# A change to a kernel

A Trainium2 kernel in Tile. Each change is traced through the code before it is run; then its result is given, and at the end why.

## The inputs

The reference program's inputs, by name, type and shape:

~~~text
L0_attn_inputs: float32 [16, 256, 128]
L0_attn_Wq: float32 [128, 32]
L0_attn_Wk: float32 [128, 32]
L0_attn_Wvdown: float32 [128, 32]
L0_attn_Wvup: float32 [32, 128]
L0_ffn_w_gate: int32 [384, 128]
L0_ffn_w_up: int32 [384, 128]
L0_ffn_w_down: int32 [128, 384]
L1_attn_Wq: float32 [4, 128, 128]
L1_attn_Wk: float32 [4, 128, 128]
L1_attn_Wv: float32 [4, 128, 128]
L1_attn_Wo: float32 [4, 128, 128]
L1_attn_bo: float32 [4, 128]
L1_attn_ln1_g: float32 [4, 128]
L1_attn_ln1_b: float32 [4, 128]
L1_attn_W1: float32 [4, 128, 512]
L1_attn_b1: float32 [4, 512]
L1_attn_W2: float32 [4, 512, 128]
L1_attn_b2: float32 [4, 128]
L1_attn_ln2_g: float32 [4, 128]
L1_attn_ln2_b: float32 [4, 128]
L1_ffn_phi: float32 [128, 64, 32]
L1_ffn_W: float32 [64, 128, 128]
L1_ffn_b: float32 [64, 128]
L2_attn_Wq: float32 [128, 128]
L2_attn_Wk: float32 [128, 128]
L2_attn_Wv: float32 [128, 128]
L2_attn_Wo: float32 [128, 128]
L2_ffn_w1: float32 [128, 512]
L2_ffn_b1: float32 [512]
L2_ffn_w2: float32 [512, 128]
L2_ffn_b2: float32 [128]
L3_attn_in_proj_w: float32 [128, 512]
L3_attn_conv_w: float32 [256, 4]
L3_attn_conv_b: float32 [256]
L3_attn_B_proj_w: float32 [128, 1024]
L3_attn_C_proj_w: float32 [128, 1024]
L3_attn_dt_bias: float32 [16]
L3_attn_A_log: float32 [16]
L3_attn_D_param: float32 [16]
L3_attn_out_proj_w: float32 [256, 128]
L3_attn_resid_mix_m: float32 [2, 128]
L3_attn_mamba_scale: float32 [128]
L3_attn_m_fc_w: float32 [128, 512]
L3_attn_m_proj_w: float32 [512, 128]
L3_attn_m_mlp_scale: float32 [128]
L3_attn_resid_mix_a: float32 [2, 128]
L3_attn_q_w: float32 [128, 128]
L3_attn_k_w: float32 [128, 32]
L3_attn_v_w: float32 [128, 32]
L3_attn_o_w: float32 [128, 128]
L3_attn_q_gain: float32 [16]
L3_attn_attn_scale: float32 [128]
L3_attn_a_fc_w: float32 [128, 512]
L3_attn_a_proj_w: float32 [512, 128]
L3_attn_a_mlp_scale: float32 [128]
L3_ffn_gate_w: float32 [128, 8]
L3_ffn_w1: float32 [8, 128, 512]
L3_ffn_w2: float32 [8, 512, 128]
~~~

## The kernel

This version passes the check below. Parts that the changes do not touch are left out, as marked.

~~~python
import math
from contextlib import ExitStack, contextmanager
import numpy as np
import concourse.bass as bass
import concourse.tile as tile
from concourse import mybir
from concourse._compat import with_exitstack
F32 = mybir.dt.float32
I32 = mybir.dt.int32
BF16 = mybir.dt.bfloat16
AF = mybir.ActivationFunctionType
ALU = mybir.AluOpType
AX = mybir.AxisListType
PSUM = bass.MemoryType.PSUM
NB, SEQ, P, D = 16, 256, 128, 128
NG, NT, GT = 8, 4, 512
BANKS = {"mm": 2, "s": 2, "o": 2, "t": 2}
MAMBA_BANKS = {"s": 6, "o": 2, "mm": "s", "t": "s"}
LAST_BANKS = {"s": 5, "sum": 2, "xin": 1, "mm": "s", "t": "s"}
ONE_RING = {"s": 8, "mm": "s", "t": "s"}
RING_BANKS = {"s": 7, "o": 1, "mm": "s", "t": "s"}
NEG = -(2.0**100)
SCAN_HEADS = [8 * c + 2 * j + u for c in range(2) for u in range(2) for j in range(4)]
LN_EPS = 1e-5
RMS_EPS = float(np.finfo(np.float32).eps)
class Pack:
    def __init__(self):
        self.parts, self.at, self.n = [], {}, 0
    def add(self, name, a):
        a = np.asarray(a)
        a = a.reshape(a.shape[0], -1)
        self.at[name] = (self.n, a.shape[1])
        self.n += a.shape[1]
        self.parts.append(a)
    def array(self):
        return np.ascontiguousarray(np.concatenate(self.parts, axis=1))
def rows_to_partitions(w):
    w = np.asarray(w)
    return w.reshape(-1, P, w.shape[1]).transpose(1, 0, 2)
def heads_padded(w):
    out = np.zeros((D, 4, 32), w.dtype)
    out[:, :, :16] = w.reshape(D, 4, 16)
    return out.reshape(D, 128)
def constants():
# ... lines 45 to 52 left out
    c.add("iota", np.tile((p % 64).astype(f), (P, 1)))
# ... lines 54 to 62 left out
    for name, fn in (("cos", np.cos), ("sin", np.sin)):
        c.add(name, np.tile(fn(ang).astype(f).reshape(2, P, 4).transpose(1, 0, 2), (1, 2, 1)))
    return c
def attention_constants():
    p = np.arange(P) % 32
    c = Pack()
    c.add("sel", ((p[:, None] < 12) & (p[:, None] % 4 == np.arange(4)[None, :])).astype(np.float32))
    c.add("rows", np.tile((p[:, None] < 12).astype(np.float32), (1, P)))
    return c
# ... lines 72 to 141 left out
def idle(n):
    for _ in range(n):
        yield
def bc(ap, axis, n):
    ap = ap.unsqueeze(axis)
    shape = list(ap.shape)
    shape[axis] = n
    return ap.to_broadcast(shape)
class Ctx:
    def __init__(self, tc, const, work, psum):
        self.tc, self.nc = tc, tc.nc
        self.c, self.work, self.psum = const, work, psum
        self.turn = 0
        self.banks = {}
        self.cb = {}
    def t(self, shape, tag, bufs=None, pool=None, dt=F32):
        return (pool or self.work).tile(list(shape), dt, tag=tag, name=tag, bufs=bufs)
    def ps(self, tag):
        if isinstance(self.banks[tag], str):
            tag = self.banks[tag]
        return self.psum.tile([P, 512], F32, tag=tag, name="ps_" + tag, bufs=self.banks[tag])
    def interleave(self, steps, depth, lead, order=1):
        steps, active = list(steps), []
        leads = [lead] * len(steps) if isinstance(lead, int) else list(lead)
        while steps or active:
            if steps and len(active) < depth and (not active or active[-1][1] >= active[-1][2]):
                active.append([steps.pop(0), 0, leads.pop(0)])
            for a in active[::order]:
                a[1] += 1
                if next(a[0], self) is self:
                    active.remove(a)
    def copy(self, out, in_):
        self.turn += 1
        if self.turn % 2:
            self.nc.vector.tensor_copy(out, in_)
        else:
            self.nc.scalar.copy(out, in_)
    def rsqrt(self, out, in_, scale, eps):
        n = int(np.prod(in_.shape[1:]))
        g = self.nc.gpsimd
        g.tensor_scalar(out, in_, scale, eps, ALU.mult, ALU.add)
        g.tensor_tensor(out, out, self.mhalf[:, :n], ALU.pow)
    def stats(self, src, kept=""):
        v = self.nc.vector
        bufs = 1 if kept else 6
        st = self.t([P, NT, 6], "ln_st", 3)
        mv = self.t([P, NT, 2], "ln_mv" + kept, bufs)
        for k in range(NT):
            v.bn_stats(out=st[:, k, :], in_=src[:, k, :])
        for k in range(NT):
            v.bn_aggr(out=mv[:, k, :], in_=st[:, k, :])
        rs = self.t([P, NT], "ln_rs" + kept, bufs)
        self.rsqrt(rs, mv[:, :, 1], 1.0, LN_EPS)
        return mv, rs
    def normed(self, out, src, mv, rs):
        for k in range(NT):
            self.nc.vector.tensor_scalar(
                out[:, k, :], src[:, k, :], mv[:, k, 0:1], rs[:, k : k + 1], ALU.subtract, ALU.mult
            )
    def stats_nb(self, src, kept=None):
        mv, rs = self.stats(src)
        g = self.nc.gpsimd
        nb, to = kept or (self.t([P, NT], "ln_nb", 6), rs)
        g.tensor_scalar(nb, mv[:, :, 0], -1.0, None, ALU.mult)
        g.tensor_tensor(nb, nb, rs, ALU.mult)
        if kept:
            g.tensor_copy(to, rs)
        return nb, to
    def normed_act(self, out, src, nb, rs):
        for t in range(NT):
            self.nc.scalar.activation(
                out[:, t, :], src[:, t, :], AF.Identity, bias=nb[:, t : t + 1], scale=rs[:, t : t + 1]
            )
    def norm_to(self, out, src, wait=1):
        mv, rs = self.stats(src)
        for _ in range(wait):
            yield
        self.normed(out, src, mv, rs)
    def norm(self, src, tag, bufs=2, wait=1):
        out = self.t([P, NT, D], tag, bufs)
        yield from self.norm_to(out, src, wait)
        return out
    def residual(self, x, y, wait=1):
        n = yield from self.norm(y, "ln_y", 2, wait)
        self.nc.gpsimd.tensor_tensor(x, x, n, ALU.add)
    def rmsnorm(self, src, tag, bufs=2, wait=0):
# ... lines 228 to 239 left out
    def transposed_ps(self, src, cols=slice(0, D)):
        out = self.ps("t")
        n = cols.stop - cols.start
        for k in range(NT):
            self.nc.tensor.transpose(out[:n, k * P : (k + 1) * P], src[:, k, cols], self.c["ident"])
        return out
    def transposed(self, src, tag, bufs=2, cols=slice(0, D)):
        n = cols.stop - cols.start
        ps = self.transposed_ps(src, cols)
        out = self.t([n, GT], tag, bufs)
        self.copy(out, ps[:n, :])
        return out
    def mm(self, out, lhsT, rhs, start=True, stop=True):
        self.nc.tensor.matmul(out, lhsT=lhsT, rhs=rhs, start=start, stop=stop, skip_group_check=True)
    def tokens_ps(self, xT, w):
        out = self.ps("mm").rearrange("p (t d) -> p t d", t=NT)
        xs = [xT] if len(xT.shape) == 2 else [xT[:, k, :] for k in range(xT.shape[1])]
        ws = [w] if len(w.shape) == 2 else [w[:, k, :] for k in range(w.shape[1])]
        for k in range(NT):
            for j, (a, b) in enumerate(zip(xs, ws, strict=True)):
                self.mm(out[:, k, :], a[:, k * P : (k + 1) * P], b, j == 0, j == len(xs) - 1)
        return out
    def tokens(self, xT, w, tag, bufs=2):
        ps = self.tokens_ps(xT, w)
        out = self.t([P, NT, D], tag, bufs)
        self.copy(out, ps)
        return out
    def attention_pools(self):
# ... lines 268 to 279 left out
        with self.tc.tile_pool(name="att", bufs=1) as pool:
            got = self.load(pool, "att")
            nc.vector.tensor_copy(self.sel, got["sel"])
            for n, a in (("ident", self.c["ident"]), ("negmask", self.c["negmask"]), ("rows", got["rows"])):
                nc.vector.tensor_copy(self.cb[n], a)
    def variants(self, src, tag):
        nc, mask = self.nc, self.c["head8"]
        out = self.t([P, 4, GT], tag, 2)
        for v in (0, 1):
            nc.scalar.activation(out[:, v, :], src, AF.Copy, scale=mask[:, v : v + 1])
        nc.gpsimd.tensor_tensor(out[:, 2:4, :], bc(src, 1, 2), bc(mask[:, 2:4], 2, GT), ALU.mult)
        return out
    def values_put(self, g, v, src):
        to = self.vm[g % 2][:, :, v, :].rearrange("p t (r n) -> p t r n", r=4)
        lo = 16 * (v % 2)
        self.nc.scalar.copy(to[:, :, :, lo : lo + 8], src)
    def turns(self, items, kinds=None):
        now = 0
        items = [[item[0], 0, item[1], item[2] if len(item) > 2 else None] for item in items]
        while items:
            order = items[:]
            if kinds:
                order.sort(key=lambda item: kinds[now % 2].index(item[3]))
            for item in order:
                for _ in range(min(3, now - item[0] + 1 - item[1])):
                    item[1] += 1
                    item[3] = next(item[2], self)
                    if item[3] is self:
                        items.remove(item)
                        break
            now += 1
    def attention_stage(self, head, early, first, tail, beside=iter(())):
        got = [{} for _ in range(NG)]
        heads = [head(g, got[g]) for g in range(NG)]
        for _ in range(first):
            next(heads[0])
        self.attention_pools()
        for _ in heads[0]:
            pass
        def batch(g, b):
            yield from self.attention(g, b, got[g])
            if b == 1:
                yield from tail(g, got[g]["yT"])
        items = [(12 * g + 6 * b, batch(g, b), "by query") for g in range(NG) for b in range(2)]
        items = items[::-1] + [(12 * g - early, heads[g]) for g in range(1, NG)] + [(9, beside)]
        with self.tc.manual_schedule():
            self.turns(items, ([None, "by query", "values", "by key"], ["values", "by key", None, "by query"]))
    def attention(self, g, b, got):
        nc, v_ = self.nc, self.nc.vector
# ... lines 329 to 335 left out
        for i in range(3):
            t, q, keys, vs = (0, q0, q0, slice(0, 4)) if i == 0 else (1, q1, both, slice(2 * i - 2, 2 * i))
            ss = [self.ps("s") for _ in rows]
            n = vs.stop - vs.start
# ... lines 340 to 356 left out
        tp = self.ps("mm")
# ... lines 358 to 365 left out
        for i in range(3):
# ... lines 367 to 376 left out
            if i < 2:
                at, n = e.rearrange("p r (v t n) -> p r v t n", v=2, t=2)[:, :, :, 0, :], 2
            else:
                at, n = e.rearrange("p r (v n) -> p r v n", v=4), 4
            nc.gpsimd.affine_select(
                at, at, [[0, 4], [0, n], [1, P]], ALU.is_ge, 0.0, base=0, channel_multiplier=-1
            )
            es.append(e)
            if i < 2:
                yield
# ... lines 387 to 395 left out
        for v in range(4):
# ... lines 397 to 400 left out
            if v % 2:
                yield "values" if v == 1 else None
        oT = self.t([P, GT], "at_oT", 1)
        nc.scalar.copy(oT, o)
        yield
        tp = self.ps("mm")
        for j in range(4):
            nc.tensor.transpose(tp[:, j * P : (j + 1) * P], oT[:, j * P : (j + 1) * P], self.c["ident"])
        yield from idle(2)
        y = self.t([P, 2, 4, 2, 2, 8], "at_y", 2)
        tp = tp.rearrange("p (w t r u n) -> p w t r u n", w=2, t=2, r=4, u=2)
        rec = self.t([P, 2, 2, 4, 2], "at_rec", 2)
        v_.reciprocal(rec, tp[:, :, :, :, :, 8])
        for w in range(2):
            v_.tensor_tensor(y[:, :, :, w], tp[:, w, :, :, :, 0:8], bc(rec[:, w], 4, 8), ALU.mult)
        yield
        tp = self.ps("mm")
        for t in range(2):
            at = y[:, t].rearrange("p r w u n -> p (r w u n)")
# ... lines 420 to 424 left out
    def blocks_transposed(self, e, n, tag):
        tp = self.ps("t")
        for j in range(n):
            self.nc.tensor.transpose(tp[:, j * P : (j + 1) * P], e[:, j * P : (j + 1) * P], self.c["ident"])
        out = self.t([P, 512], tag, 3)
        self.nc.vector.tensor_copy(out[:, : n * P], tp[:, : n * P])
        return out
    def mlp_hidden(self, xT, w1, func, b1=None, bufs=2):
        out = self.t([P, 4, GT], "mlp_h", bufs)
        for f in range(4):
            ps = self.ps("s")
            self.mm(ps, w1[:, f * P : (f + 1) * P], xT)
            bias = 0.0 if b1 is None else b1[:, f : f + 1]
            self.nc.scalar.activation(out[:, f, :], ps, func, bias=bias)
        return out
# ... lines 440 to 454 left out
        ps = k.ps("s")
# ... lines 456 to 463 left out
    def by_feature(src, tag):
        ps = k.transposed_ps(src)
        out = k.t([P, GT], tag, 2)
        nc.scalar.copy(out, ps)
        return out
    def scores(qk, b):
        s = k.ps("s")
        k.mm(s, ident, negs, True, False)
        for t in range(2):
            q = qk[0][:, (2 * b + t) * P : (2 * b + t + 1) * P]
            k.mm(s[:, t * SEQ : (t + 1) * SEQ], q, qk[1][:, b * SEQ : (b + 1) * SEQ], False, t == 1)
        return s
# ... lines 476 to 488 left out
    def weights(sc, nm):
        e = k.t([P, 512], "e", 4)
        sm = k.t([P, 2], "sm", 6)
        for t in range(2):
            sl = slice(t * SEQ, (t + 1) * SEQ)
            nc.scalar.activation(
                e[:, sl], sc[:, sl], AF.Exp, bias=nm[:, t : t + 1], scale=-scale, accum_out=sm[:, t : t + 1]
            )
        return e, sm
    def weights_T(e):
        tp = k.ps("s")
        for j in range(4):
            nc.tensor.transpose(tp[:, j * P : (j + 1) * P], e[:, j * P : (j + 1) * P], k.c["ident"])
        eT = k.t([P, 512], "eT", 3)
        nc.scalar.copy(eT, tp)
        return eT
    def product(eT, val, b):
        ps = k.ps("s")
        for t in range(2):
            for kb in range(2):
                at = (2 * t + kb) * P
                k.mm(ps[:, t * D : (t + 1) * D], eT[:, at : at + P], val[:, 2 * b + kb, :], kb == 0, kb == 1)
        return ps
    def divided(o, ps, sm, b):
        v.reciprocal(sm, sm)
        to = o[:, 2 * b : 2 * b + 2, :]
        v.tensor_tensor(to, ps[:, : 2 * D].rearrange("p (t d) -> p t d", t=2), bc(sm, 2, D), ALU.mult)
# ... lines 516 to 521 left out
        xT = by_feature(xn, "xT")
# ... lines 523 to 532 left out
        ps = k.tokens_ps(xT, wfull)
# ... lines 534 to 563 left out
        xT = by_feature(xn, "xfT")
# ... lines 565 to 584 left out
        ps = k.tokens_ps(h, down)
# ... lines 586 to 610 left out
def rest_of_l0(k, x, z, y):
    yield from k.residual(x, y, 3)
    yield
    nb, rs = k.stats_nb(x)
    yield from idle(3)
    k.normed_act(z, x, nb, rs)
# ... lines 617 to 631 left out
    def ffn(i, g):
        late = i == 3 and g in k.over
        yield from l1_ffn(k, z[g], ws[i], rows[f"b2{i}"], xn[g] if late else z[g])
        if i == 3 and not late:
            yield from idle(2)
            yield from k.residual(x[g], z[g], 2)
            yield
            yield from then(g, 2)
    at = [0, 5, 11, 16, 22] + [32 + 8 * n for n in range(4 * NG - 5)]
    items = []
# ... lines 642 to 645 left out
    items = sorted(items, key=lambda item: -item[0])
    with k.tc.manual_schedule():
        k.turns(items + [(0, rest_of_l0(k, x[NG - 1], z[NG - 1], y7))])
def l1_norm_T(k, z, g, b, wait, then):
    xn = yield from k.norm(z, "xn", 2, wait)
    yield from idle(then)
    ps = k.transposed_ps(xn)
    out = k.t([P, GT], "xT", 2)
    k.nc.scalar.activation(out, ps, AF.Identity, bias=b, scale=g)
    return out
# ... lines 656 to 661 left out
        ps = k.ps("s")
# ... lines 663 to 666 left out
    ps = k.ps("o").rearrange("p (t d) -> p t d", t=NT)
# ... lines 668 to 678 left out
    heads = [slice(32 * h, 32 * h + 32) for h in range(4)]
    tiles = lambda b: [slice((2 * b + t) * P, (2 * b + t + 1) * P) for t in range(2)]
# ... lines 681 to 684 left out
    ps = k.ps("mm")
    k.mm(ps, w["wq"], hT)
    qT = k.t([P, GT], "qT", 2)
    nc.scalar.activation(qT, ps, AF.Copy, scale=0.25)
    ps = k.ps("mm")
    k.mm(ps, w["wk"], hT)
    kT = k.t([P, GT], "kT", 3)
    nc.scalar.activation(kT, ps, AF.Identity, bias=k.c["one16"])
# ... lines 693 to 698 left out
        ps = k.ps("mm").rearrange("p (t n) -> p t n", t=2)
# ... lines 700 to 732 left out
    tp = k.ps("mm")
# ... lines 734 to 740 left out
    tp = k.ps("mm")
# ... lines 742 to 746 left out
    cps = k.ps("mm")[:, : 3 * 65].rearrange("p (u n) -> p u n", u=3)
# ... lines 748 to 756 left out
    at = ctx[:, 1:4, 0:64]
# ... lines 758 to 791 left out
    ols = [k.ps("mm")[:, : 2 * 68].rearrange("p (t n) -> p t n", t=2) for _ in halves]
# ... lines 793 to 808 left out
    tp = k.ps("mm").rearrange("p (t h n) -> p t h n", t=NT, h=4)
# ... lines 810 to 820 left out
    ps = k.tokens_ps(catT, w["wo"])
    v.tensor_tensor(z, ps, z, ALU.add)
def soft_inputs(k, x, pool):
    xs = k.dram.tile([P, NG, NT, D], F32, tag="xs", name="xs")
    xn = [pool.tile([P, NT, D], F32, tag=f"mxn{g}", name=f"mxn{g}") for g in range(NG)]
    def fill(g, wait=1):
        k.nc.sync.dma_start(out=xs[:, g], in_=x[g])
        nb, rs = k.stats_nb(x[g])
        yield from idle(wait)
        k.normed_act(xn[g], x[g], nb, rs)
    return xs, xn, fill
def soft_end(k, x, xs, rt, back):
    v, gp = k.nc.vector, k.nc.gpsimd
    k.nc.sync.dma_start(out=back, in_=xs)
    st = k.t([P, NT, 6], "ln_st", 3)
    mv = k.t([P, NT, 2], "ln_mv", 6)
    for t in range(NT):
        v.bn_stats(out=st[:, t, :], in_=x[:, t, :])
    for t in range(NT):
        v.bn_aggr(out=mv[:, t, :], in_=st[:, t, :])
    rs = k.t([P, NT], "ln_rs", 6)
    gp.tensor_tensor(rs, mv[:, :, 1], rt, ALU.mult)
    gp.tensor_tensor(rs, rs, rt, ALU.mult)
    k.rsqrt(rs, rs, 1.0, LN_EPS)
    gp.tensor_tensor(rs, rs, rt, ALU.mult)
    yield from idle(2)
    k.normed(x, x, mv, rs)
    gp.tensor_tensor(x, back, x, ALU.add)
def stage_soft_moe(k, x, w, wdram, bdram, xn, xs, fill):
    nc, v = k.nc, k.nc.vector
    ident = k.c["ident"]
    phi = w["phi"]
    blocks, bs = 8, 2 * P
    sums = k.t([P, 2, NB], "sums", 1)
    xT = {}
    tile_of = lambda b, t: (b // 2, 2 * (b % 2) + t)
    lgs = [k.t([P, 2, NB, bs], f"lg{i}", 1) for i in range(2)]
    y = k.t([P, 2, NB, D + 1], "my", 1)
    nc.gpsimd.memset(y[:, :, :, D : D + 1], 1.0)
    top = [k.t([P, 2, NB], "mtop", 4)]
    nc.gpsimd.memset(top[0], NEG)
    fade, less = {}, {}
    quarter = k.t([P, P], "mquarter", 1, dt=BF16)
    v.tensor_copy(quarter, w["quarter"])
    bias = k.t([P, 16 * D], "mbias", 1, dt=BF16)
    def biases():
        left = k.t([P, 16 * D], "mdisp", 3)
        nc.gpsimd.memset(left, 0.0)
        for i in range(3):
            nc.sync.dma_start(out=left[32 * i : 32 * i + 4, :], in_=bdram)
        nc.gpsimd.tensor_copy(bias, left)
        for i in (1, 2):
            for at in (slice(32, 64), slice(64, P))[i - 1 :]:
                nc.gpsimd.tensor_tensor(left[at, :], left[at, :], bias[at, :], ALU.subtract)
                nc.gpsimd.tensor_copy(bias[at, :], left[at, :])
    def late(g):
        y = k.t([P, NT, D], "slT", 3)
        yield from k.norm_to(y, xn[g])
        nc.gpsimd.tensor_tensor(x[g], x[g], y, ALU.add)
        yield
        yield from fill(g)
    def logits(n):
        lg = lgs[n % 2]
        part = k.t([P, 2, NB], "mpart", 2)
        for b in range(NB):
            if n == 0 and b % 2 == 0:
                xT[b // 2] = k.transposed(xn[b // 2], f"mxT{b // 2}", 1)
            ps = k.ps("s").rearrange("p (t n) -> p t n", t=2)
            for t in range(2):
                g, at = tile_of(b, t)
                k.mm(ps[:, t, :], xT[g][:, at * P : (at + 1) * P], phi[:, n * bs : (n + 1) * bs])
            nc.scalar.copy(lg[:, :, b, :], ps)
            v.tensor_reduce(part[:, :, b], ps, AX.X, ALU.max)
            yield
        new = k.t([P, 2, NB], "mtop", 4)
        v.tensor_tensor(new, top[-1], part, ALU.max)
        f = fade[n] = k.t([P, 2, NB], "mfade", 3)
        v.tensor_tensor(f, top[-1], new, ALU.subtract)
        nc.scalar.activation(f, f, AF.Exp)
        top.append(new)
        less[n] = k.t([P, 2, NB], "mless", 3)
        v.tensor_scalar(less[n], new, -1.0, None, ALU.mult)
    def slots(n):
        lg = lgs[n % 2]
        disp, rest = {}, []
        def maxima(c, t):
            src = lg[:, t, :, c * P : (c + 1) * P]
            e = disp[c, t] = k.t([P, NB, P], "mdisp", 3)
            m = k.t([P, P], "mm", 1)
            v.tensor_tensor(e[:, 0:8, :], src[:, 0:8, :], src[:, 8:16, :], ALU.max)
            v.tensor_tensor(e[:, 0:4, :], e[:, 0:4, :], e[:, 4:8, :], ALU.max)
            v.tensor_tensor(e[:, 0:2, :], e[:, 0:2, :], e[:, 2:4, :], ALU.max)
            v.tensor_tensor(m, e[:, 0, :], e[:, 1, :], ALU.max)
            v.tensor_tensor(e, src, bc(m, 1, NB), ALU.subtract)
            nc.scalar.activation(e, e, AF.Exp)
        def weights(c, t):
            e = disp[c, t]
            s = k.t([P, 4, P], "msum", 1)
            v.tensor_tensor(s, e[:, 0:4, :], e[:, 4:8, :], ALU.add)
            for i in (8, 12):
                v.tensor_tensor(s, s, e[:, i : i + 4, :], ALU.add)
            for i in (2, 1):
                v.tensor_tensor(s[:, 0:i, :], s[:, 0:i, :], s[:, i : 2 * i, :], ALU.add)
            r = k.t([P, P], "mrec", 1)
            v.reciprocal(r, s[:, 0, :])
            v.tensor_tensor(e, e, bc(r, 1, NB), ALU.mult)
        def inputs(c, half):
            out = k.t([P, 8, P], "slT", 3)
            for q in range(2):
                ps = k.ps("mm").rearrange("p (b n) -> p b n", b=4)
                for i in range(4):
                    b = 8 * half + 4 * q + i
                    for t in range(2):
                        g, at = tile_of(b, t)
                        k.mm(ps[:, i, :], xn[g][:, at, :], disp[c, t][:, b, :], t == 0, t == 1)
                nc.scalar.copy(out[:, 4 * q : 4 * q + 4, :], ps)
            return out
        def experts(c, half, slT):
            pss = [k.ps("mm") for _ in range(2)]
            at = (2 * n + c) * D
            for ps in pss:
                k.mm(ps, quarter, bc(bias[:, at : at + D], 1, 4), True, False)
            for q, ps in enumerate(pss):
                for i in range(4):
                    for e in range(4):
                        k.mm(
                            ps[32 * e : 32 * e + 32, i * P : (i + 1) * P],
                            slT[:, 4 * q + i, 32 * e : 32 * e + 32],
                            wc[c][:, e, :],
                            False,
                            True,
                        )
                b = 8 * half + 4 * q
                nc.scalar.copy(y[:, c, b : b + 4, 0:D], ps.rearrange("p (b n) -> p b n", b=4))
        wc = []
        for c in range(2):
            at = 2 * n + c
            wc.append(k.t([P, 4, D], "mw", 2))
            nc.sync.dma_start(out=wc[c].rearrange("p n d -> p (n d)"), in_=wdram[:, at * 512 : (at + 1) * 512])
        maxima(0, 0)
        yield
        maxima(0, 1)
        yield
        weights(0, 0)
        yield
        maxima(1, 0)
        yield
        weights(0, 1)
        yield
        yield
        yield
        a = inputs(0, 0)
        yield
        b = inputs(0, 1)
        yield
        weights(1, 0)
        yield
        maxima(1, 1)
        yield
        experts(0, 0, a)
        yield
        weights(1, 1)
        yield
        yield
        a = inputs(1, 0)
        yield
        experts(1, 0, a)
        yield
        experts(0, 1, b)
        yield
        b = inputs(1, 1)
        yield
        experts(1, 1, b)
    def share(n):
        lg = lgs[n % 2]
        got = k.t([P, 2, NB], "mgot", 2)
        f = fade[n]
        for b in range(NB):
            for t in range(2):
                at = lg[:, t, b, :]
                nc.scalar.activation(at, at, AF.Exp, bias=less[n][:, t, b : b + 1])
            tp = k.ps("t")
            for c in range(2):
                for t in range(2):
                    at = (2 * c + t) * P
                    nc.tensor.transpose(tp[:, at : at + P], lg[:, t, b, c * P : (c + 1) * P], ident)
            e = k.t([P, 512], "meT", 2)
            nc.scalar.copy(e, tp)
            ps = k.ps("o")[:, : 2 * (D + 1)].rearrange("p (t n) -> p t n", t=2)
            for t in range(2):
                for c in range(2):
                    at = (2 * c + t) * P
                    k.mm(ps[:, t, :], e[:, at : at + P], y[:, c, b, :], c == 0, c == 1)
            for t in range(2):
                g, at = tile_of(b, t)
                if n:
                    v.scalar_tensor_tensor(x[g][:, at, :], x[g][:, at, :], f[:, t, b : b + 1], ps[:, t, 0:D], ALU.mult, ALU.add)
                else:
                    v.tensor_copy(x[g][:, at, :], ps[:, t, 0:D])
            nc.scalar.copy(got[:, :, b], ps[:, :, D])
            if n == blocks - 1 and b % 2:
                parts.append(end(b // 2, f, got))
            yield
        if n == 0:
            v.tensor_copy(sums, got)
        elif n < blocks - 1:
            v.tensor_tensor(sums, sums, f, ALU.mult)
            v.tensor_tensor(sums, sums, got, ALU.add)
    def end(g, f, got):
        bs = slice(2 * g, 2 * g + 2)
        r = k.t([P, 2, 2], "mend", 3)
        v.tensor_tensor(r, sums[:, :, bs], f[:, :, bs], ALU.mult)
        v.tensor_tensor(r, r, got[:, :, bs], ALU.add)
        rt = k.over[g] if g in k.over else k.t([P, NT], "mendt", 3)
        v.reciprocal(rt.rearrange("p (b t) -> p t b", b=2), r)
        if g in k.over:
            return
        back = k.t([P, NT, D], "slT", 3)
        yield from soft_end(k, x[g], xs[:, g], rt, back)
        yield
        if g == 0:
            k.stats_nb(x[g], k.kept)
    for n in range(-2, blocks):
        parts = [
            share(n) if n >= 0 else None,
            logits(n + 2) if n + 2 < blocks else None,
            slots(n + 1) if 0 <= n + 1 < blocks else None,
        ]
        if n == -2:
# ... lines 1050 to 1056 left out
def stage_l2_attn(k, x, w, xs, decays):
    nc, v = k.nc, k.nc.vector
    def beside():
        for g, rt in k.over.items():
            yield from soft_end(k, x[g], xs[:, g], rt, k.t([P, NT, D], "back", 1))
            yield
        yield from decays
    def head(g, got):
        yield
        if g == 0:
            xn = k.t([P, NT, D], "xn", 1)
            k.normed_act(xn, x[g], *k.kept)
            yield from idle(3)
        else:
            xn = yield from k.norm(x[g], "xn", 1, 2)
            yield
        ps = k.transposed_ps(xn)
        xT = k.t([P, GT], "xT", 2)
        nc.scalar.copy(xT, ps)
        yield from idle(2)
        ps = k.ps("mm")
        k.mm(ps, w["wk"], xT)
        got["kT"] = k.t([P, GT], "kT", 3)
        nc.scalar.copy(got["kT"], ps)
        yield
        ps = k.ps("mm")
        k.mm(ps, w["wq"], xT)
        got["qT"] = k.t([P, GT], "qT", 2)
        v.tensor_scalar(got["qT"], ps, 8.0**-0.5, None, ALU.mult)
        yield
        got["km"] = k.variants(got["kT"], "km")
        yield from idle(6)
        got["qm"] = k.variants(got["qT"], "qm")
        yield from idle(2)
        ps = k.tokens_ps(xT, w["wv"]).rearrange("p t (r v d) -> p t r v d", r=4, v=4)
        for n in range(4):
            k.values_put(g, n, ps[:, :, :, n, :])
        yield
    def tail(g, yT):
        yield
        ps = k.tokens_ps(yT, w["wo"])
        y = k.t([P, NT, D], "y", 2)
        nc.scalar.copy(y, ps)
        yield
        yield from k.residual(x[g], y, 2)
        if g == 0:
            yield from idle(2)
            mv, rs = k.stats(x[g])
            yield from idle(2)
            nc.scalar.copy(k.kept2[0], mv)
            nc.scalar.copy(k.kept2[1], rs)
    k.attention_stage(head, 10, 4, tail, beside())
def l2_ffn(k, x, w, b2, got=None):
    v = k.nc.vector
# ... lines 1111 to 1116 left out
    ps = k.transposed_ps(xn)
    xT = k.t([P, GT], "nT", 3)
# ... lines 1119 to 1122 left out
        ps = k.ps("s")
# ... lines 1124 to 1127 left out
    ps = k.tokens_ps(h, w["w2"].rearrange("p (c n) -> p c n", c=4))
# ... lines 1129 to 1136 left out
    yield
def l3_decays(k, rows, lm, pool):
    nc, v = k.nc, k.nc.vector
    e = k.t([P, 16], "sp_e", 1, pool)
# ... lines 1141 to 1164 left out
        for at in (0, SEQ):
# ... lines 1166 to 1182 left out
    ps = k.transposed_ps(xm)
# ... lines 1184 to 1186 left out
    ps = k.transposed_ps(n)
# ... lines 1188 to 1193 left out
        ps = k.ps("mm")
# ... lines 1195 to 1211 left out
        ps = k.ps("mm")
# ... lines 1213 to 1215 left out
        ps = k.ps("t")
# ... lines 1217 to 1222 left out
def l3_scan(k, g, xm, w, lm, got):
# ... lines 1224 to 1226 left out
    def project(j):
        out = []
        for name in "BC":
            ps = k.ps("mm")
            k.mm(ps, w[name][:, j * P : (j + 1) * P], got["xmT"])
            s = k.t([P, GT], name + "T", 4)
            nc.scalar.copy(s, ps)
            out.append(s)
        pairs.append(out)
# ... lines 1236 to 1240 left out
    for t in range(10):
        if t < 8:
            n, new = SEQ * (t % 2), []
            for i in range(2):
                B, C = pairs[2 * (t // 2) + i]
# ... lines 1246 to 1258 left out
            v.scalar_tensor_tensor(yc, yc, w["D"][:, t // 8 : t // 8 + 1], y, ALU.mult, ALU.add)
# ... lines 1260 to 1278 left out
    ps = k.tokens_ps(val, w["out"].rearrange("p (c n) -> p c n", c=2))
# ... lines 1280 to 1282 left out
def scaled(k, w, row):
    w = w.rearrange("p (c n) -> p c n", n=D)
    k.nc.vector.tensor_tensor(w, w, bc(row, 1, w.shape[1]), ALU.mult)
# ... lines 1286 to 1298 left out
    ps = k.transposed_ps(n)
# ... lines 1300 to 1304 left out
        ps = k.ps("s")
# ... lines 1306 to 1310 left out
    ps = k.tokens_ps(h, proj.rearrange("p (c n) -> p c n", c=4))
    yield
    v.tensor_tensor(x, ps, x, ALU.add)
    yield
def l3_rotated(k, xa, w, bufs=1, pool=None):
    nc, v = k.nc, k.nc.vector
    sq = k.t([P, NT, D], "rms_sq", min(bufs, 2))
    nc.gpsimd.tensor_tensor(sq, xa, xa, ALU.mult)
    yield from idle(3)
    ss = k.t([P, NT], "rms_ss", 3)
    v.tensor_reduce(ss, sq, AX.X, ALU.add)
    rs = k.t([P, NT], "rms_rs", 3)
    k.rsqrt(rs, ss, 1.0 / D, RMS_EPS)
    yield from idle(2)
    n = k.t([P, NT, D], "n", bufs)
    v.tensor_tensor(n, xa, bc(rs, 2, D), ALU.mult)
    yield
    ps = k.transposed_ps(n)
    nT = k.t([P, GT], "nT", bufs)
    nc.scalar.copy(nT, ps)
    yield from idle(2)
    qkv = k.t([P, NT, 288], *(("gate", 2) if pool else ("qkv", 1)))
    for t in range(NT):
        ps = k.ps("mm")
        k.mm(ps[:, :288], nT[:, t * P : (t + 1) * P], w["qkv"])
        nc.scalar.copy(qkv[:, t, :], ps[:, :288])
        if t % 2:
            yield
    qk = qkv[:, :, 0:256].rearrange("p t (h d) -> p t h d", d=8)
    sq = k.t([P, NT, 256], *(("val", 2) if pool else ("sq", 1)))
    tmp = sq.rearrange("p t (h d) -> p t h d", d=8)
    nc.gpsimd.tensor_tensor(tmp, qk, qk, ALU.mult)
    vs = k.t([P, NT, 32], "vs", 1 if pool else 2, pool)
    nc.gpsimd.tensor_copy(vs, qkv[:, :, 256:288])
    yield from idle(3)
    ss = k.t([P, NT * 32], "ss", 2)
    v.tensor_reduce(ss, sq.rearrange("p t (h d) -> p (t h) d", d=8), AX.X, ALU.add)
    v.tensor_scalar(ss, ss, 1.0 / 8, RMS_EPS, ALU.mult, ALU.add)
    yield
    nc.scalar.activation(ss, ss, AF.Sqrt)
    yield
    v.reciprocal(ss, ss)
    yield from idle(2)
    v.tensor_tensor(qk, qk, bc(ss.rearrange("p (t h) -> p t h", t=NT), 3, 8), ALU.mult)
    yield
    x1, x2 = qk[:, :, :, 0:4], qk[:, :, :, 4:8]
    trig = {n: bc(k.c[n].rearrange("p (t d) -> p t d", t=NT), 2, 32) for n in ("cos", "sin")}
    rot = k.t([P, NT, 256], "rot", 1, pool)
    r4 = rot.rearrange("p t (h d) -> p t h d", d=8)
    nc.gpsimd.tensor_tensor(r4[:, :, :, 0:4], x1, trig["cos"], ALU.mult)
    nc.gpsimd.tensor_tensor(r4[:, :, :, 4:8], x2, trig["cos"], ALU.mult)
    yield
    v.tensor_tensor(tmp[:, :, :, 0:4], x2, trig["sin"], ALU.mult)
    v.tensor_tensor(tmp[:, :, :, 4:8], x1, trig["sin"], ALU.mult)
    yield from idle(2)
    v.tensor_tensor(r4[:, :, :, 0:4], r4[:, :, :, 0:4], tmp[:, :, :, 0:4], ALU.add)
    v.tensor_tensor(r4[:, :, :, 4:8], r4[:, :, :, 4:8], tmp[:, :, :, 4:8], ALU.subtract)
    return rot, vs
def l3_gqa(k, x, xa, w, gain, mix, first):
    nc, v = k.nc, k.nc.vector
    def head(g, got):
        if g == 0:
            yield
            rot, vs = first
        else:
            rot, vs = yield from l3_rotated(k, xa[g], w)
        yield
        ps = k.transposed_ps(rot, slice(P, 2 * P))
        got["kT"] = k.t([P, GT], "kT", 3)
        nc.scalar.copy(got["kT"], ps)
        yield
        got["qT"] = k.t([P, GT], "qT", 2)
        v.tensor_scalar(got["qT"], k.transposed_ps(rot, slice(0, P)), gain, 1.0 / math.sqrt(8.0), ALU.mult, ALU.mult)
        yield
        got["km"] = k.variants(got["kT"], "km")
        yield from idle(6)
        for t in range(NT):
            src = vs[:, t, :].rearrange("p (r d) -> p r d", r=4)
            to = k.vm[g % 2][:, t].rearrange("p v (r n) -> p v r n", r=4)
            for u in range(2):
                nc.scalar.copy(to[:, u::2, :, 16 * u : 16 * u + 8], bc(src, 1, 2))
        yield from idle(2)
        got["qm"] = k.variants(got["qT"], "qm")
        yield
    def tail(g, yT):
        yield
        ps = k.tokens_ps(yT, w["o"])
        y = k.t([P, NT, D], "y", 2)
        nc.scalar.copy(y, ps)
        yield
        nc.gpsimd.tensor_tensor(xa[g], xa[g], y, ALU.add)
        yield
        if g == 0:
            ss = k.t([P, NT], "last_ss", 1)
            sq = k.t([P, D], "last_sq", 1)
            for t in range(NT):
                nc.scalar.activation(sq, xa[g][:, t, :], AF.Square, accum_out=ss[:, t : t + 1])
            yield
            k.rsqrt(k.kept[0], ss, 1.0 / D, RMS_EPS)
    k.attention_stage(head, 26, 5, tail, next_mix(k, x[NG - 1], xa[NG - 1], mix, k.kept2))
def next_mix(k, x, xm, mix, norm):
    nc = k.nc
    n0 = k.t([P, NT, D], "y", 2)
    k.normed(n0, x, *norm)
    nc.gpsimd.tensor_tensor(n0, n0, bc(mix[:, D : 2 * D], 1, NT), ALU.mult)
    yield from idle(2)
    nc.vector.tensor_tensor(xm, xm, bc(mix[:, 0:D], 1, NT), ALU.mult)
    nc.gpsimd.tensor_tensor(xm, xm, n0, ALU.add)
    yield
def stage_trunk(k, x, l2, b2, w, rows, lm, xm, first, pool):
    nc, v = k.nc, k.nc.vector
    mix_m, mix_a = rows["resid_mix_m"], rows["resid_mix_a"]
    msum = k.t([P, D], "msum", 1)
    k.scan_val = [k.t([P, NT, 16, 32], f"scan_val{i}", 1) for i in range(2)]
    got = [{} for _ in range(NG)]
    def before(g):
        yield from l2_ffn(k, x[g], l2, b2, k.kept2 if g == 0 else None)
        yield from idle(at[g] - 23 - early[g])
        if g == 0:
            nc.gpsimd.tensor_tensor(msum, mix_m[:, 0:D], mix_m[:, D : 2 * D], ALU.add)
# ... lines 1431 to 1444 left out
    def behind(g):
        yield from l3_mid_mlp(k, xm[g], w["mfc"], w["mproj"])
        if g == NG - 1:
            nc.vector.tensor_copy(k.kept2[0], got[g]["norm"][0])
            nc.vector.tensor_copy(k.kept2[1], got[g]["norm"][1])
        else:
            yield from next_mix(k, x[g], xm[g], mix_a, got[g]["norm"])
    def rotate():
        first.extend((yield from l3_rotated(k, xm[0], w, 3, pool)))
    at = [23 + 8 * g for g in range(NG)]
    early = [4 * min(g, 2) + 8 * max(g - 2, 0) for g in range(NG)]
    items = [(at[g] - 2, l3_scan(k, g, xm[g], w, lm, got[g])) for g in range(NG)]
# ... lines 1457 to 1465 left out
    slots, sums = {}, {}
# ... lines 1467 to 1481 left out
        ps = k.transposed_ps(n)
# ... lines 1483 to 1496 left out
        ps = k.tokens_ps(h, w["aproj"].rearrange("p (c n) -> p c n", c=4))
# ... lines 1498 to 1510 left out
        ps = k.transposed_ps(xn[g])
        xT = k.t([P, GT], "xT", 2)
        nc.scalar.copy(xT, ps)
        yield
        ps = k.ps("s")
# ... lines 1516 to 1533 left out
        ps = k.ps("s")
# ... lines 1535 to 1550 left out
        ps = k.ps("s")
# ... lines 1552 to 1560 left out
        slot = slots[q] = k.t([P, 2, rows], "slot", 3)
# ... lines 1562 to 1565 left out
        def one_hot(i):
            b, r = nb * q + i, i * ne + 2 * pair
            hot = k.t([P, 2, P], "hot", 6)
            by_expert = hot.rearrange("p t (e c) -> p t e c", e=2)
            v.tensor_tensor(by_expert, bc(iota, 1, 2), bc(slots[q][:, :, r : r + 2], 3, cap), ALU.is_equal)
            back = k.t([P, 2, P], "back", 6)
            at = b * ne + 2 * pair
            nc.gpsimd.tensor_tensor(
                back.rearrange("p t (e c) -> p t e c", e=2), by_expert, bc(probs[:, :, at : at + 2], 3, cap), ALU.mult
            )
            return hot, back
# ... lines 1577 to 1609 left out
        ps = k.ps("s").rearrange("p (b d) -> p b d", b=nb)
# ... lines 1611 to 1641 left out
    items = []
    for q in range(4):
        items += [(23 + 8 * q + 2 * pair, pair_of(q, pair)) for pair in range(4)]
    items = items[::-1] + [((16, 24, 32, 40)[q], selection(q)) for q in range(4)]
# ... lines 1646 to 1649 left out
def program(ctx: ExitStack, tc: tile.TileContext, xin, dram, at, out):
    nc = tc.nc
    pool = lambda name, side="left", **kw: tc.tile_pool(name=name, bufs=1, side=side, **kw)
    weights = {}
    def opened(name, side):
        weights[name] = pool(name, side)
        return weights[name].__enter__()
    def closed(name):
        weights[name].__exit__(None, None, None)
    def load(p, name, only=None, dt=F32):
        got = {}
        for n, (a, width) in at[name].items():
            if only is not None and n not in only:
                continue
            src = dram[name][:, a : a + width]
            t = p.tile([src.shape[0], width], dt, tag=f"{name}_{n}", name=f"{name}_{n}")
            nc.sync.dma_start(out=t, in_=src)
            got[n] = t
        return got
    def load_rows(p, name):
        n = dram[name].shape[1]
        t = p.tile([P, n], F32, tag=name, name=name)
        nc.sync.dma_start(out=t, in_=dram[name].to_broadcast([P, n]))
        return {x: t[:, a : a + w] for x, (a, w) in at[name].items()}
    base = ctx.enter_context(pool("base"))
    p0 = opened("w0", "right")
    x = [base.tile([P, NT, D], F32, tag=f"x{g}", name=f"x{g}") for g in range(NG)]
    for g in range(NG):
# ... lines 1678 to 1682 left out
        elif g == 2:
            l0f = load(p0, "l0f", dt=I32)
    const.update(load(base, "const", set(at["const"]) - {"ident", "negmask"}))
    k = Ctx(tc, const, None, None)
    k.load = load
    k.mhalf = base.tile([P, P], F32, tag="mhalf", name="mhalf")
    nc.gpsimd.memset(k.mhalf, -0.5)
    k.over = {g: base.tile([P, NT], F32, tag=f"over{g}", name=f"over{g}") for g in (NG - 2, NG - 1)}
    k.kept2 = [base.tile(shape, F32, tag=f"kept2{n}", name=f"kept2{n}") for n, shape in enumerate(([P, NT, 2], [P, NT]))]
    k.kept = [base.tile([P, NT], F32, tag=f"kept{n}", name=f"kept{n}") for n in range(2)]
    rows1 = load_rows(base, "l1rows")
    @contextmanager
    def phase(name, banks=BANKS, side="left"):
        with pool("work_" + name, side) as k.work, tc.tile_pool(name="psum_" + name, bufs=1, space=PSUM) as k.psum:
            k.banks = banks
            yield
    def stage(name, side, fn, *args, banks=BANKS):
        with phase(name, banks, side):
            fn(k, x, *args)
    pa = opened("wa", "left")
    l1 = [load(pa, f"l1_{i}") for i in range(4)]
    k.dram = ctx.enter_context(tc.tile_pool(name="spill", bufs=1, space=bass.MemoryType.DRAM))
    pz = opened("z", "left")
    z = [pz.tile([P, NT, D], F32, tag=f"z{g}", name=f"z{g}") for g in range(NG)]
    hand = [pz.tile(shape, F32, tag=f"hand_{n}", name=f"hand_{n}") for n, shape in (("y", [P, NT, D]), ("xT", [P, GT]))]
    stage("l0", "left", stage_l0, l0, l0v, l0f, z, l1[0], *hand, banks=ONE_RING)
    closed("w0")
    l2 = load(opened("wb", "right"), "l2")
    psoft = opened("soft", "right")
    l1f = load(psoft, "l1f")
    xs, xn, fill = soft_inputs(k, x, psoft)
    stage("l1a", "left", stage_l1_attn, l1, rows1, z, fill, xn, *hand, banks=RING_BANKS)
    closed("z")
    closed("wa")
    stage("l1f", "left", stage_soft_moe, l1f, dram["l1fw"], dram["l1fb"], xn, xs, fill)
    closed("soft")
    pe = opened("we", "right")
    last = load(pe, "l3", {"afc", "aproj"})
    pc = opened("wc", "right")
    l3 = load(pc, "l3", set(at["l3"]) - set(last))
    l3.update(last)
    rows3 = load_rows(pc, "l3rows")
    pl = opened("lm", "right")
    lm = pl.tile([P, 16, SEQ + P], F32, tag="lm", name="lm")
    stage("l2a", "left", stage_l2_attn, l2, xs, l3_decays(k, rows3, lm, pl), banks=RING_BANKS)
    pm = opened("xm", "left")
    xm = [pm.tile([P, NT, D], F32, tag=f"xm_{g}", name=f"xm_{g}") for g in range(NG)]
    with pool("first", "left") as pf:
        first = []
        stage("l3m", "left", stage_trunk, l2, rows1["l2b2"], l3, rows3, lm, xm, first, pf, banks=MAMBA_BANKS)
        closed("lm")
        with phase("l3g", RING_BANKS):
            l3_gqa(k, x, xm, l3, l3["gain"], rows3["resid_mix_a"], first)
    closed("wc")
    pd = opened("wd", "right")
    last.update(load(pd, "moe"))
    en = [pd.tile([P, NT, D], F32, tag=f"exn{g}", name=f"exn{g}") for g in range(NG)]
    probs = pd.tile([P, 2, NB * 8], F32, tag="probs", name="probs")
# ... lines 1741 to 1745 left out
def kernel(**inputs):
    import concourse.bacc as bacc
    from concourse.bass_utils import run_bass_kernel_spmd
    inputs = {n: np.asarray(a) for n, a in inputs.items()}
# ... lines 1750 to 1753 left out
    aps = {
        n: nc.dram_tensor(n, a.shape, mybir.dt.from_np(a.dtype), kind="ExternalInput").ap() for n, a in arrays.items()
    }
    out = nc.dram_tensor("out_0", (NB, SEQ, D), F32, kind="ExternalOutput").ap()
# ... lines 1758 to 1764 left out
~~~

## The check

Each version is built for the chip and then run in the instruction-level simulator with its race detector on. The run must end, and the outputs must be finite and agree with the reference within bounds. A version can fail by a data race, a semaphore race, a deadlock, NaN or inf, wrong values, a read of memory that it has not written, or a refusal by the build. The simulator fills memory that was never written with NaN and refuses most reads of bytes that still belong to an earlier tile. Tile gives a tile its slot at its first write; tiles of one tag take their slots in the order in which the code first writes them, while other ready work may be reordered; a deadlock over slots is found when the kernel is built. The race detector takes semaphore waits and drains, with what follows from them, as order. Queue order serves between TensorE's matmuls and transposes, except in the row-tile case below; on another engine it does not order a compute instruction's write after an earlier compute instruction's read, whatever the distance. It also counts as data races, when nothing orders them, two engines on one PSUM bank and 32-partition quadrant, reads included; two matmuls from different row tiles of one tiling mode into one bank and quadrant; and two Pool instructions in which different Q7 cores both read or both write the same 16 partitions, the cores being counted from each operand's start partition. A wait on an engine's compute instruction covers its earlier compute instructions. Most reads of SBUF or PSUM bytes last written under another tensor's name are refused, padding included.

## Change 1, to the kernel above

~~~diff
--- before.py
+++ after.py
@@ -321,7 +321,7 @@
             if b == 1:
                 yield from tail(g, got[g]["yT"])
         items = [(12 * g + 6 * b, batch(g, b), "by query") for g in range(NG) for b in range(2)]
-        items = items[::-1] + [(12 * g - early, heads[g]) for g in range(1, NG)] + [(9, beside)]
+        items = items[::-1] + [(12 * g - early, heads[g]) for g in range(1, NG)] + [(10, beside)]
         with self.tc.manual_schedule():
             self.turns(items, ([None, "by query", "values", "by key"], ["values", "by key", None, "by query"]))
     def attention(self, g, b, got):
@@ -402,18 +402,17 @@
                 yield "values" if v == 1 else None
         oT = self.t([P, GT], "at_oT", 1)
         nc.scalar.copy(oT, o)
-        yield
+        yield from idle(2)
         tp = self.ps("mm")
         for j in range(4):
             nc.tensor.transpose(tp[:, j * P : (j + 1) * P], oT[:, j * P : (j + 1) * P], self.c["ident"])
-        yield from idle(2)
         y = self.t([P, 2, 4, 2, 2, 8], "at_y", 2)
         tp = tp.rearrange("p (w t r u n) -> p w t r u n", w=2, t=2, r=4, u=2)
         rec = self.t([P, 2, 2, 4, 2], "at_rec", 2)
         v_.reciprocal(rec, tp[:, :, :, :, :, 8])
         for w in range(2):
             v_.tensor_tensor(y[:, :, :, w], tp[:, w, :, :, :, 0:8], bc(rec[:, w], 4, 8), ALU.mult)
-        yield
+        yield from idle(2)
         tp = self.ps("mm")
         for t in range(2):
             at = y[:, t].rearrange("p r w u n -> p (r w u n)")
@@ -849,8 +848,8 @@
 def stage_soft_moe(k, x, w, wdram, bdram, xn, xs, fill):
     nc, v = k.nc, k.nc.vector
     ident = k.c["ident"]
-    phi = w["phi"]
     blocks, bs = 8, 2 * P
+    phis = [w["phi0"]]
     sums = k.t([P, 2, NB], "sums", 1)
     xT = {}
     tile_of = lambda b, t: (b // 2, 2 * (b % 2) + t)
@@ -864,7 +863,7 @@
     v.tensor_copy(quarter, w["quarter"])
     bias = k.t([P, 16 * D], "mbias", 1, dt=BF16)
     def biases():
-        left = k.t([P, 16 * D], "mdisp", 3)
+        left = k.t([P, 16 * D], "mdisp", 4)
         nc.gpsimd.memset(left, 0.0)
         for i in range(3):
             nc.sync.dma_start(out=left[32 * i : 32 * i + 4, :], in_=bdram)
@@ -874,13 +873,17 @@
                 nc.gpsimd.tensor_tensor(left[at, :], left[at, :], bias[at, :], ALU.subtract)
                 nc.gpsimd.tensor_copy(bias[at, :], left[at, :])
     def late(g):
-        y = k.t([P, NT, D], "slT", 3)
+        y = k.t([P, NT, D], "slT", 2)
         yield from k.norm_to(y, xn[g])
         nc.gpsimd.tensor_tensor(x[g], x[g], y, ALU.add)
         yield
         yield from fill(g)
     def logits(n):
         lg = lgs[n % 2]
+        phi = phis[n]
+        if n + 1 < blocks:
+            phis.append(k.t([P, bs], "mphi", 2))
+            nc.sync.dma_start(out=phis[-1], in_=w["phi"][:, (n + 1) * bs : (n + 2) * bs])
         part = k.t([P, 2, NB], "mpart", 2)
         for b in range(NB):
             if n == 0 and b % 2 == 0:
@@ -888,7 +891,7 @@
             ps = k.ps("s").rearrange("p (t n) -> p t n", t=2)
             for t in range(2):
                 g, at = tile_of(b, t)
-                k.mm(ps[:, t, :], xT[g][:, at * P : (at + 1) * P], phi[:, n * bs : (n + 1) * bs])
+                k.mm(ps[:, t, :], xT[g][:, at * P : (at + 1) * P], phi)
             nc.scalar.copy(lg[:, :, b, :], ps)
             v.tensor_reduce(part[:, :, b], ps, AX.X, ALU.max)
             yield
@@ -905,7 +908,7 @@
         disp, rest = {}, []
         def maxima(c, t):
             src = lg[:, t, :, c * P : (c + 1) * P]
-            e = disp[c, t] = k.t([P, NB, P], "mdisp", 3)
+            e = disp[c, t] = k.t([P, NB, P], "mdisp", 4)
             m = k.t([P, P], "mm", 1)
             v.tensor_tensor(e[:, 0:8, :], src[:, 0:8, :], src[:, 8:16, :], ALU.max)
             v.tensor_tensor(e[:, 0:4, :], e[:, 0:4, :], e[:, 4:8, :], ALU.max)
@@ -925,7 +928,7 @@
             v.reciprocal(r, s[:, 0, :])
             v.tensor_tensor(e, e, bc(r, 1, NB), ALU.mult)
         def inputs(c, half):
-            out = k.t([P, 8, P], "slT", 3)
+            out = k.t([P, 8, P], "slT", 2)
             for q in range(2):
                 ps = k.ps("mm").rearrange("p (b n) -> p b n", b=4)
                 for i in range(4):
@@ -967,6 +970,7 @@
         yield
         weights(0, 1)
         yield
+        maxima(1, 1)
         yield
         yield
         a = inputs(0, 0)
@@ -975,20 +979,17 @@
         yield
         weights(1, 0)
         yield
-        maxima(1, 1)
-        yield
         experts(0, 0, a)
         yield
+        yield
         weights(1, 1)
-        yield
-        yield
+        yield from idle(4)
         a = inputs(1, 0)
+        experts(0, 1, b)
+        yield
+        b = inputs(1, 1)
         yield
         experts(1, 0, a)
-        yield
-        experts(0, 1, b)
-        yield
-        b = inputs(1, 1)
         yield
         experts(1, 1, b)
     def share(n):
@@ -1035,7 +1036,7 @@
         v.reciprocal(rt.rearrange("p (b t) -> p t b", b=2), r)
         if g in k.over:
             return
-        back = k.t([P, NT, D], "slT", 3)
+        back = k.t([P, NT, D], "slT", 2)
         yield from soft_end(k, x[g], xs[:, g], rt, back)
         yield
         if g == 0:
@@ -1062,14 +1063,14 @@
             yield
         yield from decays
     def head(g, got):
-        yield
         if g == 0:
+            yield
             xn = k.t([P, NT, D], "xn", 1)
             k.normed_act(xn, x[g], *k.kept)
             yield from idle(3)
         else:
             xn = yield from k.norm(x[g], "xn", 1, 2)
-            yield
+            yield from idle(2)
         ps = k.transposed_ps(xn)
         xT = k.t([P, GT], "xT", 2)
         nc.scalar.copy(xT, ps)
@@ -1078,12 +1079,11 @@
         k.mm(ps, w["wk"], xT)
         got["kT"] = k.t([P, GT], "kT", 3)
         nc.scalar.copy(got["kT"], ps)
-        yield
         ps = k.ps("mm")
         k.mm(ps, w["wq"], xT)
         got["qT"] = k.t([P, GT], "qT", 2)
         v.tensor_scalar(got["qT"], ps, 8.0**-0.5, None, ALU.mult)
-        yield
+        yield from idle(2)
         got["km"] = k.variants(got["kT"], "km")
         yield from idle(6)
         got["qm"] = k.variants(got["qT"], "qm")
@@ -1314,9 +1314,10 @@
     yield
 def l3_rotated(k, xa, w, bufs=1, pool=None):
     nc, v = k.nc, k.nc.vector
+    apart = lambda n, even: idle(n if pool else even)
     sq = k.t([P, NT, D], "rms_sq", min(bufs, 2))
     nc.gpsimd.tensor_tensor(sq, xa, xa, ALU.mult)
-    yield from idle(3)
+    yield from apart(3, 4)
     ss = k.t([P, NT], "rms_ss", 3)
     v.tensor_reduce(ss, sq, AX.X, ALU.add)
     rs = k.t([P, NT], "rms_rs", 3)
@@ -1324,7 +1325,7 @@
     yield from idle(2)
     n = k.t([P, NT, D], "n", bufs)
     v.tensor_tensor(n, xa, bc(rs, 2, D), ALU.mult)
-    yield
+    yield from apart(1, 2)
     ps = k.transposed_ps(n)
     nT = k.t([P, GT], "nT", bufs)
     nc.scalar.copy(nT, ps)
@@ -1335,7 +1336,7 @@
         k.mm(ps[:, :288], nT[:, t * P : (t + 1) * P], w["qkv"])
         nc.scalar.copy(qkv[:, t, :], ps[:, :288])
         if t % 2:
-            yield
+            yield from apart(1, 2 if t == 1 else 1)
     qk = qkv[:, :, 0:256].rearrange("p t (h d) -> p t h d", d=8)
     sq = k.t([P, NT, 256], *(("val", 2) if pool else ("sq", 1)))
     tmp = sq.rearrange("p t (h d) -> p t h d", d=8)
@@ -1346,9 +1347,9 @@
     ss = k.t([P, NT * 32], "ss", 2)
     v.tensor_reduce(ss, sq.rearrange("p t (h d) -> p (t h) d", d=8), AX.X, ALU.add)
     v.tensor_scalar(ss, ss, 1.0 / 8, RMS_EPS, ALU.mult, ALU.add)
-    yield
+    yield from apart(1, 0)
     nc.scalar.activation(ss, ss, AF.Sqrt)
-    yield
+    yield from apart(1, 2)
     v.reciprocal(ss, ss)
     yield from idle(2)
     v.tensor_tensor(qk, qk, bc(ss.rearrange("p (t h) -> p t h", t=NT), 3, 8), ALU.mult)
@@ -1359,10 +1360,10 @@
     r4 = rot.rearrange("p t (h d) -> p t h d", d=8)
     nc.gpsimd.tensor_tensor(r4[:, :, :, 0:4], x1, trig["cos"], ALU.mult)
     nc.gpsimd.tensor_tensor(r4[:, :, :, 4:8], x2, trig["cos"], ALU.mult)
-    yield
+    yield from apart(1, 0)
     v.tensor_tensor(tmp[:, :, :, 0:4], x2, trig["sin"], ALU.mult)
     v.tensor_tensor(tmp[:, :, :, 4:8], x1, trig["sin"], ALU.mult)
-    yield from idle(2)
+    yield from apart(2, 3)
     v.tensor_tensor(r4[:, :, :, 0:4], r4[:, :, :, 0:4], tmp[:, :, :, 0:4], ALU.add)
     v.tensor_tensor(r4[:, :, :, 4:8], r4[:, :, :, 4:8], tmp[:, :, :, 4:8], ALU.subtract)
     return rot, vs
@@ -1374,14 +1375,13 @@
             rot, vs = first
         else:
             rot, vs = yield from l3_rotated(k, xa[g], w)
-        yield
+        yield from idle(2)
         ps = k.transposed_ps(rot, slice(P, 2 * P))
         got["kT"] = k.t([P, GT], "kT", 3)
         nc.scalar.copy(got["kT"], ps)
-        yield
         got["qT"] = k.t([P, GT], "qT", 2)
         v.tensor_scalar(got["qT"], k.transposed_ps(rot, slice(0, P)), gain, 1.0 / math.sqrt(8.0), ALU.mult, ALU.mult)
-        yield
+        yield from idle(2)
         got["km"] = k.variants(got["kT"], "km")
         yield from idle(6)
         for t in range(NT):
@@ -1407,7 +1407,7 @@
                 nc.scalar.activation(sq, xa[g][:, t, :], AF.Square, accum_out=ss[:, t : t + 1])
             yield
             k.rsqrt(k.kept[0], ss, 1.0 / D, RMS_EPS)
-    k.attention_stage(head, 26, 5, tail, next_mix(k, x[NG - 1], xa[NG - 1], mix, k.kept2))
+    k.attention_stage(head, 30, 6, tail, next_mix(k, x[NG - 1], xa[NG - 1], mix, k.kept2))
 def next_mix(k, x, xm, mix, norm):
     nc = k.nc
     n0 = k.t([P, NT, D], "y", 2)
@@ -1709,7 +1709,11 @@
     closed("w0")
     l2 = load(opened("wb", "right"), "l2")
     psoft = opened("soft", "right")
-    l1f = load(psoft, "l1f")
+    l1f = load(psoft, "l1f", {"quarter"})
+    a, width = at["l1f"]["phi"]
+    l1f["phi"] = dram["l1f"][:, a : a + width]
+    l1f["phi0"] = psoft.tile([P, 2 * P], F32, tag="phi0", name="phi0")
+    nc.sync.dma_start(out=l1f["phi0"], in_=l1f["phi"][:, : 2 * P])
     xs, xn, fill = soft_inputs(k, x, psoft)
     stage("l1a", "left", stage_l1_attn, l1, rows1, z, fill, xn, *hand, banks=RING_BANKS)
     closed("z")
~~~

### Trace

1. Hunks in order.
- `attention_stage`: `beside` starts at turn 10, not 9.
- `attention`: the yields around `tp`, `at_oT`, `at_y` and `at_rec` move. They were 1+2+1 and are now 2+0+2.
- `stage_soft_moe`: `phi` becomes a list `phis`, made of `phi0` plus tag `mphi` (2 slots, filled by DMA). `mdisp` goes from 3 to 4 slots and `slT` from 3 to 2. `maxima(1, 1)`, `experts` and `inputs` move.
- `stage_l2_attn.head`: yields move, and the kT and qT projections share a segment.
- `l3_rotated`: `apart` gives new idle counts when `pool` is None.
- `l3_gqa.head`: yields move, `early` goes from 26 to 30 and `first` from 5 to 6.
- `program`: only `quarter` is loaded from l1f. `phi` becomes a DRAM slice, and `phi0` is a new tile.

2. Space in the soft MoE. `mdisp` is 16·128·4 = 8192 B, so one more slot adds 8 KiB. `slT` loses 4 KiB. The resident phi was 2048·4 = 8 KiB and is now 1 KiB of `phi0` plus 2 KiB of `mphi`. The net is 8−4−8+3 = −1 KiB, so space cannot be the refusal.

3. Is phi always written before it is read? `phi0` has its DMA in `program`. `logits(0)` appends columns 256:512 as `phis[1]`, `logits(3)` appends 1024:1280, and `logits(6)` appends the last, 1792:2048. `logits(7)` is stopped by `if n + 1 < blocks`. `phis[3]` reuses the slot of `phis[1]`, whose last matmul belongs to `logits(1)`, one loop trip earlier. The source is the same kind of DRAM slice that `load` uses. This closes.

4. Does `experts` overwrite `y` before `share(n)` has read it? `share` reads `y[:, c, b, :]` for block b in segment b+1. The new `slots` runs: 1 max00, 2 max01, 3 w00, 4 max10, 5 w01, 6 max11, 7 empty, 8 in00, 9 in01, 10 w10, 11 exp00, 12 empty, 13 w11, 14–16 empty, 17 in10 and exp01, 18 in11, 19 exp10, 20 exp11. exp00 writes blocks 0–7 in segment 11, after `share` passed b=7 in segment 8. exp01 writes blocks 8–15 in segment 17, after b=15 in segment 16. A later start of `slots` only adds margin. The driver lines are left out, but with equal segments the values hold.

5. `slT` with 2 slots. in00 takes slot A and in01 takes B. exp00 frees A before in10 takes it, and `experts(0, 1, b)` frees B before `b = inputs(1, 1)`. In `end`, a `back` lives about three segments and ends arrive every two, so two are live. `mdisp`'s four tiles are all consumed within one `slots` run. No cycle appears in the printed order.

6. `attention`. The total of yields stays 4, so the second `tp = self.ps("mm")` keeps its turn. The first `tp` was held over two yields and is now written and read in one segment, so the ring `s` of 7 carries less. `at_oT` lives one turn longer, while batches are 6 turns apart. This closes on the printed lines; the rest of `attention` is left out.

7. `stage_l2_attn.head` for g≥1. Old: stats 2, normed 4, xT 5, kT 7, qT 8, km 9. New: stats 1, normed 3, xT 5, kT and qT 7, km 9. `xn` (1 slot) is held from segment 3 to 5. With starts at 12g−10 = 2, 14, and so on, heads are 12 turns apart and none needs to catch up. Good.

8. `l3_rotated` with `pool` None, then `l3_gqa.head`. Old segments: sq 1, ss 4, n 6, nT 7, qkv 9–10, square 11, Sqrt 15, reciprocal 16, multiply 18, rot 19, tmp 20, final 22, kT 23, km 25. New segments: sq 1, ss 5, n 7, nT 9, qkv 11 and 13, square 14, Sqrt 17, reciprocal 19, multiply 21, rot and tmp 22, final 25, kT and qT 27, km 29. Steady state: km falls on turn 12g−26+24 = 12g−2 before and 12g−30+28 = 12g−2 after. Heads are 12 apart, and `qkv` is held over segments 11–22, so steady heads fit.

9. The first heads are not steady. `turns` advances each item by `min(3, now - item[0] + 1 - item[1])`. Starts were −14, −2, 10 and become −18, −6, 6.
- Old g=1 after turn t: min(3t+3, t+15). It runs segments 19–21 in turn 6.
- Old g=2: t+3. It reaches `qkv`, segment 9, in turn 6. g=1 comes first in the list (both are of kind None, and the sort is stable), and its last `qkv` reader is segment 20. The old order was exactly tight and sound.
- New g=1: 3t+3 up to turn 8. Segment 15 ends turn 4, Sqrt (17) is in turn 5, and the last `qkv` readers (22) are in turn 7.
- New g=2: min(3t+3, t+7): 3, 6, 9, 10, 11. It reaches segment 11 in turn 4.

10. Can g=2's `qkv` write wait harmlessly? `qkv` has one slot: `("qkv", 1)`. g=2's `nc.scalar.copy(qkv[:, t, :], ps[:, :288])` in turn 4 needs g=1's tile released. That needs the multiply of segment 21 and the rot and tmp of 22. The multiply needs `v.reciprocal(ss, ss)`, which needs g=1's `nc.scalar.activation(ss, ss, AF.Sqrt)`, issued in turn 5 on the same ScalarE. The Trainium skill's PSUM page states that ScalarE's queue is strict FIFO. With the order as written, the copy waits for Sqrt and Sqrt stands behind the copy: a cycle.

11. Would the old code already contain such a pattern? `rms_sq` has one slot, and g=2's first write in turn 0 precedes g=1's reduce in turn 1. There the Pool write waits for a VectorE reduce that needs only the earlier Pool square, so no cycle forms. A write ahead of its release is therefore tolerated when the engines can still advance; `qkv` differs because the release runs through ScalarE itself.

12. Another overlap: `nT` (1 slot) is written by g=2 in turn 2, while g=1's segment 13 matmuls are in turn 4. Those matmuls need `nT` of g=1 and free ring banks. The banks held by attention are in left-out lines, so no verdict rests on this.

13. Could reordering save step 10? Ready work may move, so Sqrt could be placed before the blocked copy if the scheduler were free. The stage runs under `self.tc.manual_schedule()`, whose name and careful use by turns point to the written order per engine. That is the one uncertainty.

14. Weighing: the soft MoE, `attention` and l2 changes close. The shift to `early` 30, with three segments per turn for heads 1 and 2, puts the second head's `qkv` copy ahead of the first head's Sqrt on ScalarE with a single slot. A slot deadlock found at build is the forecast; a pass remains possible if the schedule lifts Sqrt over the copy.

Verdict before the run: it deadlocks (chance of passing: 36 in 100).

### Result

The version deadlocked.

~~~text
DeadlockException: Deadlock detected!
Tile qkv_24808 (needed by I-24811, InstTensorCopy from kernel.py::1337) is waiting for a slot of tag 'qkv' (without tag= or offset=, a tile's tag is its name) of pool 'work_l3g' (bufs=1); all of that tag's slots are held by qkv_24791.
Tile ps_s_24854 (needed by I-24858, InstMatmult from kernel.py::253) is waiting for a slot of tag 's' of pool 'psum_l3g' (bufs=7); all of that tag's slots are held by ps_s_24809, ps_s_24812, ps_s_24842, ps_s_24845, ps_s_24851, ps_s_24852, ps_s_24853.
If the tiles on a line above must be live at the same time, raise bufs= for their tag or give some of them another tag.
[cut]
~~~

## Trying a fix

Steps 9 and 10 found it: qkv_24808 is head 2's tile, qkv_24791 head 1's, in the one slot. The changed `early` set it off; ps_s_24854 likely follows. For every `qkv` reader to precede head 2's copy in turn 4, head 1 must finish segment 22 by turn 4: five catch-up segments per turn suffice, without another slot or moved steady turns.

~~~diff
--- before.py
+++ after.py
@@ -294,5 +294,5 @@
         lo = 16 * (v % 2)
         self.nc.scalar.copy(to[:, :, :, lo : lo + 8], src)
-    def turns(self, items, kinds=None):
+    def turns(self, items, kinds=None, most=3):
         now = 0
         items = [[item[0], 0, item[1], item[2] if len(item) > 2 else None] for item in items]
@@ -302,5 +302,5 @@
                 order.sort(key=lambda item: kinds[now % 2].index(item[3]))
             for item in order:
-                for _ in range(min(3, now - item[0] + 1 - item[1])):
+                for _ in range(min(most, now - item[0] + 1 - item[1])):
                     item[1] += 1
                     item[3] = next(item[2], self)
@@ -324,5 +324,5 @@
         items = items[::-1] + [(12 * g - early, heads[g]) for g in range(1, NG)] + [(10, beside)]
         with self.tc.manual_schedule():
-            self.turns(items, ([None, "by query", "values", "by key"], ["values", "by key", None, "by query"]))
+            self.turns(items, ([None, "by query", "values", "by key"], ["values", "by key", None, "by query"]), 5)
     def attention(self, g, b, got):
         nc, v_ = self.nc, self.nc.vector
~~~

Head 1 ends turns 0 to 4 at segments 5, 10, 15, 20, 23; head 2 at 5, 8, 9, 10, 11. Head 1 precedes head 2 within turn 4, so every `qkv` reader precedes the copy. `n`, `nT` and `sq` also close. No memory is added. The risk is denser early use of ring `s` beside attention's left-out lines, or a fault this one hid; a pass is more likely. Chance of passing: 77 in 100.

The patched version passed the check.

The run confirms that five catch-up segments clear the deadlock with one `qkv` slot kept; the patched version was not run on a chip. It cures the fault for the check and gives up no part of the change, only the limit of three for heads 1 and 2. There is no spare turn: head 1 reaches segment 22 in turn 4, just ahead of head 2's copy. That `ps_s_24854` follows from the same fault stays likely, since attention's lines are left out.

## Why change 1 failed

Where the written order per engine is kept, as under `manual_schedule()`, a write that needs a taken slot may be issued ahead of the slot's release only if that release needs nothing that stands behind the write in its queue, or behind other work that waits for the write. Here it needs g=1's `AF.Sqrt`, which stands behind the copy on ScalarE in the written order that `manual_schedule()` keeps. In the passing kernel g=2 reached `qkv` in turn 6, after g=1's Sqrt in turn 4 and behind its last readers.

On a chip. The build stops while the instructions are being ordered, so no program exists and nothing reaches a chip.

The trace in hindsight. Steps 8 to 10 decided it, and their recount agrees with the message. Step 13 rested on a guess, that `manual_schedule()` keeps the written order; the result fits that, since Sqrt was evidently not lifted over the copy. Step 12 left `nT` open because bank use is in left-out lines; the visible part of the message names `qkv` and the `s` ring and not `nT`, so likely that write got through. Steps 4 to 6 also lean on left-out driver and attention lines; the patched version keeps those edits and passed.

To carry over. When start offsets or idle counts of generators under a catch-up scheduler change, tabulate the first turns, not only the steady spacing. Under `manual_schedule()`, for each tag whose slots are all taken, check that the old owner's release needs no instruction that stands behind the next owner's write on its engine, or behind work on any engine that waits for that write.
